# A change to a kernel

A Trainium2 kernel in Tile for eight cores. Each change is traced through the code before it is run; then its result is given, and at the end why.

## The inputs

From the reference program:

~~~python
kernel_name = 'mk_xattn_seq_d1_seqx_r2_07db13'
_drawn_inputs = setup_float32
def setup_float32(seed: int=0):
    np.random.seed(seed)
    _w = jnp.asarray
    def _rec_inputs():
        import jax
        import jax.numpy as jnp
        _rk = jax.random.key(0)
        x = -7.109e-05 + 0.9999 * jax.random.normal(jax.random.fold_in(_rk, 1), (8, 224, 512), jnp.float32)
        _lenS = 224 - jax.random.randint(jax.random.fold_in(_rk, 7), (8,), 0, max(1, 224 // 4) + 1, jnp.int32)
        _lenS2 = 750 - jax.random.randint(jax.random.fold_in(_rk, 8), (8,), 0, max(1, 750 // 4) + 1, jnp.int32)
        _ctx_1024P = jax.random.normal(jax.random.fold_in(_rk, 11), (8, 16, 512), jnp.float32)
        _ctx_1024c = jax.random.dirichlet(jax.random.fold_in(_rk, 511), 0.3 * jnp.ones((16,), jnp.float32), (8, 750))
        _ctx_1024t = jnp.einsum('bsk,bkd->bsd', _ctx_1024c, _ctx_1024P)
        _ctx_1024t = _ctx_1024t * jax.lax.rsqrt(jnp.mean(jnp.square(_ctx_1024t)) + 1e-12) * 0.953939
        ctx_1024 = -5.72187e-05 + 0.999849 * (_ctx_1024t + 0.3 * jax.random.normal(jax.random.fold_in(_rk, 611), (8, 750, 512), jnp.float32))
        return (x, ctx_1024)
    x, ctx_1024 = _rec_inputs()
    def _L0_xattn_setup():
        import jax, jax.numpy as jnp
        import numpy as np
        TOPK = 10
        NUM_HEADS = 16
        key = jax.random.key(0)
        ks = jax.random.split(key, 8)
        B, N, S, D = (32, 1024, 1024, 512)
        sc = 1.0 / np.sqrt(D)
        return {'base_hidden': jax.random.normal(ks[0], (B, N, D), jnp.float32), 'scaffold_hidden': jax.random.normal(ks[1], (B, S, D), jnp.float32), 'in_proj_w': jax.random.normal(ks[2], (3 * D, D), jnp.float32) * sc, 'in_proj_b': jax.random.normal(ks[3], (3 * D,), jnp.float32) * 0.02, 'out_w': jax.random.normal(ks[4], (D, D), jnp.float32) * sc, 'out_b': jax.random.normal(ks[5], (D,), jnp.float32) * 0.02, 'score_w': jax.random.normal(ks[6], (1, D), jnp.float32) * sc, 'score_b': jax.random.normal(ks[7], (1,), jnp.float32) * 0.02}
    _L0_xattn_all = _L0_xattn_setup()
    _L0_xattn_in = {k: v for k, v in _L0_xattn_all.items() if k in ('in_proj_w', 'in_proj_b', 'out_w', 'out_b', 'score_w', 'score_b')}
    del _L0_xattn_all
    return {'x': x, 'ctx_1024': ctx_1024, 'L0_xattn_in_proj_w': _L0_xattn_in['in_proj_w'], 'L0_xattn_in_proj_b': _L0_xattn_in['in_proj_b'], 'L0_xattn_out_w': _L0_xattn_in['out_w'], 'L0_xattn_out_b': _L0_xattn_in['out_b'], 'L0_xattn_score_w': _L0_xattn_in['score_w'], 'L0_xattn_score_b': _L0_xattn_in['score_b']}
def setup_float32(seed=0):
    import zlib
    import numpy as np
    out = dict(_drawn_inputs(seed))
    spreads = {}
    factors = {'L0_xattn_in_proj_b': 8.0, 'L0_xattn_out_b': 8.0}
    for name, (base, spread) in spreads.items():
        noise = np.random.default_rng([zlib.crc32(name.encode()), seed]).standard_normal(out[name].shape)
        drawn = base * np.exp(spread * noise) if base else spread * noise
        out[name] = jnp.asarray(drawn.astype(out[name].dtype))
    for name, factor in factors.items():
        out[name] = (out[name] * factor).astype(out[name].dtype)
    return out
def setup_inputs():
    return {k: jnp.asarray(v).astype(jnp.bfloat16) for k, v in setup_float32(0).items()}
~~~

## The kernel

This version passes the check below.

~~~python
import numpy as np
import concourse.bass as bass
import concourse.tile as tile
from concourse import mybir
BF = mybir.dt.bfloat16
F32 = mybir.dt.float32
U32 = mybir.dt.uint32
I32 = mybir.dt.int32
ALU = mybir.AluOpType
ACTF = mybir.ActivationFunctionType
AX = mybir.AxisListType
ET = mybir.EngineType
B, N, D, S, H, DH, K = 8, 224, 512, 750, 16, 32, 10
NT = 112
NC, KC = 6, 125
LIMIT = 1e17
def input_shard_spec():
    eight = ("core_a", "core_b", "hbm")
    return {"ctx_1024": (eight, None, None), "L0_xattn_out_w": (("core_a", "core_b"), "hbm")}
def kernel(tc, ins, outs):
    nc = tc.nc
    x, ctx = ins["x"], ins["ctx_1024"]
    w_in, b_in = ins["L0_xattn_in_proj_w"], ins["L0_xattn_in_proj_b"]
    w_out, b_out = ins["L0_xattn_out_w"], ins["L0_xattn_out_b"]
    w_sc = ins["L0_xattn_score_w"]
    out = outs[0]
    outf = out[:, :, :].rearrange("b n d -> (b n) d")
    scale = float(1.0 / np.sqrt(np.float32(DH)))
    v, a, pe, gp, sp = nc.vector, nc.scalar, nc.tensor, nc.gpsimd, nc.sync
    vcopy, acopy = v.tensor_copy, a.copy
    with tc.sbuf_pool(name="sb", bufs=1) as sb, tc.psum_pool(name="ps", bufs=8) as pp, tc.manual_schedule(
        engines={ET.PE, ET.DVE, ET.Activation, ET.SP, ET.Pool}
    ):
        def bank(shape, dt=F32, name="bank"):
            return pp.tile(shape, dt, name=name, tag="bank")
        x_sb = sb.tile([NT, 2, D], BF, name="x_sb")
        wq_sb = sb.tile([128, 4, D], BF, name="wq_sb")
        wv_sb = sb.tile([128, 256], BF, name="wv_sb")
        wo_sb = sb.tile([128, 256], BF, name="wo_sb")
        wk_sb = sb.tile([128, 4, D], BF, name="wk_sb")
        c_sb = sb.tile([KC, NC, D], BF, name="c_sb")
        ws_row = sb.tile([128, D], BF, name="ws_row")
        b12 = sb.tile([128, 128], BF, name="b12")
        bo_row = sb.tile([128, D], BF, name="bo_row")
        zt = sb.tile([128, 512], BF, name="zt")
        ident = sb.tile([128, 128], BF, name="ident")
        v.memset(b12[:], 0.0)
        v.memset(zt[:], 0.0)
        v.memset(ident[:], 0.0)
        gp.memset(ws_row[:], 0.0)
        onehot = sb.tile([NT, 2, 128], BF, name="onehot")
        gp.memset(onehot[:], 0.0)
        gp.dma_start(out=wo_sb[:], in_=w_out[:, :])
        gp.dma_start(out=b12[0:12, :], in_=b_in[:].rearrange("(o d) -> o d", o=12))
        v.memset(bo_row[:], 0.0)
        pid = sp.partition_id()
        c_d = ctx[0, :, :].rearrange("(k p) d -> p k d", p=KC)
        wk_d = w_in[D : 2 * D, :].rearrange("(c p) d -> p c d", p=128)
        x_d = x[bass.ds(pid, 1), :, :].rearrange("b (t p) d -> p (b t) d", p=NT)
        a.dma_start(out=c_sb[:, 0:2, :], in_=c_d[:, 0:2, :])
        a.dma_start(out=ws_row[0:1, :], in_=w_sc[:, :])
        for t in range(2):
            sp.dma_start(out=x_sb[:, t, :], in_=x_d[:, t, :])
        wq_d = w_in[0:D, :].rearrange("(c p) d -> p c d", p=128)
        for i in range(2):
            sp.dma_start(out=wq_sb[:, 2 * i : 2 * i + 2, :], in_=wq_d[:, 2 * i : 2 * i + 2, :])
        sp.dma_start(out=wv_sb[:], in_=w_in[bass.ds((pid // 2) * 128 + 2 * D, 128), bass.ds((pid % 2) * 256, 256)])
        sp.dma_start(out=c_sb[:, 2:3, :], in_=c_d[:, 2:3, :])
        sp.dma_start(out=c_sb[:, 3:5, :], in_=c_d[:, 3:5, :])
        sp.dma_start(out=wk_sb[:, 0:2, :], in_=wk_d[:, 0:2, :])
        sp.dma_start(out=c_sb[:, 5:6, :], in_=c_d[:, 5:6, :])
        sp.dma_start(out=wk_sb[:, 2:4, :], in_=wk_d[:, 2:4, :])
        xf = x[:, :, :].rearrange("b n d -> (b n) d")
        ones = sb.tile([1, 128], BF, name="ones")
        v.memset(ones[:], 1.0)
        onesb = sb.tile([128, 128], BF, name="onesb")
        v.memset(onesb[:], 1.0)
        oT = [sb.tile([128, 2, 128], BF, name=f"oT{h}") for h in range(2)]
        for h in range(2):
            v.memset(oT[h][:], 0.0)
        thr = sb.tile([NT, 2, N], F32, name="thr")
        v.memset(thr[:], -1e-37)
        seg = sb.tile([80, 7], F32, name="seg")
        v.memset(seg[:], float(N))
        hm = sb.tile([128, 4, K], F32, name="hm")
        v.memset(hm[:], 0.0)
        for j in range(4):
            v.memset(hm[32 * j : 32 * j + 32, j, :], scale)
        sel = sb.tile([128, 12, 40], BF, name="sel")
        v.memset(sel[:], 0.0)
        junk0 = sb.tile([1, 1], BF, name="junk0")
        a.activation(junk0[:], ones[:, 0:1], ACTF.Exp)
        gp.affine_select(out=ident[:], in_=ident[:], compare_op=ALU.not_equal, fill=1.0, base=0,
                         pattern=[[-1, 128]], channel_multiplier=1)
        identf = sb.tile([NT, NT], F32, name="identf")
        vcopy(identf[:], ident[:NT, :NT])
        for t in range(2):
            gp.affine_select(out=thr[:, t, :], in_=thr[:, t, :], compare_op=ALU.is_gt, fill=0.0, base=t * NT,
                             pattern=[[-1, N]], channel_multiplier=1)
        iota10 = sb.tile([NT, K], F32, name="iota10")
        gp.iota(iota10[:], pattern=[[1, K]], base=0, channel_multiplier=0, allow_small_or_imprecise_dtypes=True)
        rowid = sb.tile([NT, 2], BF, name="rowid")
        gp.iota(rowid[:], pattern=[[NT, 2]], base=0, channel_multiplier=1, allow_small_or_imprecise_dtypes=True)
        gp.affine_select(out=sel[:], in_=sel[:], compare_op=ALU.not_equal, fill=1.0, base=0,
                         pattern=[[-1, 12], [0, 40]], channel_multiplier=1)
        gp.affine_select(out=seg[:], in_=seg[:], compare_op=ALU.is_ge, fill=0.0, base=0,
                         pattern=[[-10, 7]], channel_multiplier=1)
        gp.dma_start(out=bo_row[0:1, :], in_=b_out[:].rearrange("(o d) -> o d", o=1))
        boff = sb.tile([80, 1], F32, name="boff")
        idx_b = sb.tile([80, 1], BF, name="idx_b")
        idx_i = sb.tile([70, 1], U32, name="idx_i")
        gate = sb.tile([1, 8], BF, name="gate")
        gate2 = sb.tile([1, 8], BF, name="gate2")
        def dummy(n, width=512):
            wt = bank([128, 512], name="warm")
            for _ in range(n):
                pe.matmul(wt[:, :width], lhsT=zt[:, 0:128], rhs=zt[:, :width], start=True, stop=True)
        def t_group(src, k, r):
            ps = bank([128, 4, 128], BF, name="tps")
            for c in range(4):
                pe.transpose(ps[:, c, :r], src[:r, k, c * 128 : (c + 1) * 128], ident[:r, :r])
            return ps
        cT = sb.tile([128, 4, S + 3], BF, name="cT")
        v.memset(cT[:, :, S : S + 3], 0.0)
        def c_group(k, eng):
            ps = t_group(c_sb, k, KC)
            eng(cT[:, :, k * KC : (k + 1) * KC], ps[:, :, :KC])
        wvo = sb.tile([128, 2, 2, 128], BF, name="wvo")
        wqT = sb.tile([128, 4, D], BF, name="wqT")
        w2T = sb.tile([128, 8, 2, 2, 128], BF, name="w2T")
        idx_mine = sb.tile([K, 1], F32, name="idx_mine")
        idx_all = sb.tile([80, 1], F32, name="idx_all")
        rows_all = sb.tile([80, D], BF, name="rows_all")
        mine = sb.tile([K, D], BF, name="mine")
        with tc.collective(replica_groups=[list(range(8))],
                           shared_outs=[idx_all[:], rows_all[:], w2T[:]], sems=3) as cc:
            dummy(5)
            dummy(1, 256)
            wps = bank([NT, D], name="wps")
            pe.matmul(wps[:], lhsT=onesb[:, :NT], rhs=ws_row[:], start=True, stop=True)
            c_group(0, acopy)
            c_group(1, acopy)
            dummy(1, 128)
            sval = sb.tile([NT, 2], F32, name="sval")
            rank = sb.tile([NT, 2, 2], F32, name="rank")
            less = sb.tile([NT, 2, K], F32, name="less")
            for t in range(2):
                junk = sb.tile([NT, D], F32, name=f"junka{t}")
                v.scalar_tensor_tensor(out=junk[:], in0=x_sb[:, t, :], scalar=1.0, in1=wps[:], op0=ALU.mult,
                                       op1=ALU.mult, accum_out=sval[:, t : t + 1])
            def wq_group(g, eng):
                ps = t_group(wq_sb, g, 128)
                eng(wqT[:, :, g * 128 : (g + 1) * 128], ps[:])
            for half in range(2):
                srow = bank([NT, NT], name="srow")
                pe.transpose(srow[:], sval[:, half : half + 1].to_broadcast([NT, NT]), identf[:])
                for t in range(2):
                    junk = sb.tile([NT, NT], F32, name=f"junkb{half}{t}")
                    v.scalar_tensor_tensor(out=junk[:], in0=srow[:], scalar=sval[:, t : t + 1],
                                           in1=thr[:, t, half * NT : (half + 1) * NT],
                                           op0=ALU.subtract, op1=ALU.is_gt, accum_out=rank[:, half, t : t + 1])
                if half == 0:
                    gp.tensor_tensor(out=less[:], in0=iota10[:].unsqueeze(1).to_broadcast([NT, 2, K]),
                                     in1=rank[:, 0, :].unsqueeze(2).to_broadcast([NT, 2, K]), op=ALU.subtract)
                    wq_group(0, acopy)
            wq_group(1, acopy)
            wq_group(2, acopy)
            v.tensor_tensor(out=onehot[:, :, :K], in0=less[:],
                            in1=rank[:, 1, :].unsqueeze(2).to_broadcast([NT, 2, K]), op=ALU.is_equal)
            wq_group(3, vcopy)
            pv = bank([128, 2, 2, 128], BF, name="pv")
            for i, src in enumerate((wv_sb, wo_sb)):
                for c in range(2):
                    pe.transpose(pv[:, i, c, :], src[:, c * 128 : (c + 1) * 128], ident[:])
            c_group(2, acopy)
            qps = [bank([128, 2, K], name="qps") for _ in range(2)]
            for h in range(2):
                pe.matmul(qps[h][:], lhsT=b12[:], rhs=sel[:, 2 * h : 2 * h + 2, :K], start=True, stop=False)
            xs_ps = bank([128, 4, K], name="xs_ps")
            for c in range(4):
                for t in range(2):
                    pe.matmul(xs_ps[:, c, :], lhsT=x_sb[:, t, c * 128 : (c + 1) * 128], rhs=onehot[:, t, :K],
                              start=(t == 0), stop=(t == 1))
            xsT = sb.tile([128, 4, K], BF, name="xsT")
            vcopy(xsT[:], xs_ps[:])
            ips = bank([K, 1], name="ips")
            for t in range(2):
                pe.matmul(ips[:], lhsT=onehot[:, t, :K], rhs=rowid[:, t : t + 1], start=(t == 0), stop=(t == 1))
            vcopy(idx_mine[:], ips[:])
            vcopy(wvo[:], pv[:])
            c_group(3, acopy)
            qbd = sb.tile([128, 4, 4, K], BF, name="qbd")
            for h in range(2):
                for gg in range(2):
                    g = 2 * h + gg
                    for c in range(4):
                        pe.matmul(qps[h][:, gg, :], lhsT=wqT[:, c, g * 128 : (g + 1) * 128], rhs=xsT[:, c, :],
                                  start=False, stop=(gg == 1 and c == 3))
                v.tensor_tensor(out=qbd[:, 2 * h : 2 * h + 2, :, :],
                                in0=qps[h][:].unsqueeze(2).to_broadcast([128, 2, 4, K]),
                                in1=hm[:].unsqueeze(1).to_broadcast([128, 2, 4, K]), op=ALU.mult)
            qk = sb.tile([128, 4, 160], BF, name="qk")
            tp4 = t_group(c_sb, 4, KC)
            def keyed(h):
                for i in range(2):
                    kps = bank([128, 2, 80], name="kps")
                    for c in (2 * i, 2 * i + 1):
                        for gg in range(2):
                            g = 2 * h + gg
                            pe.matmul(kps[:, c % 2, gg * 40 : gg * 40 + 40], lhsT=wk_sb[:, g, c * 128 : (c + 1) * 128],
                                      rhs=qbd[:, g, :, :], start=True, stop=True)
                    (vcopy if i == 0 else acopy)(qk[:, 2 * i : 2 * i + 2, h * 80 : h * 80 + 80], kps[:])
            keyed(0)
            acopy(cT[:, :, 4 * KC : 5 * KC], tp4[:, :, :KC])
            i0 = cc.remote_dma_broadcast_einops(idx_all[:], idx_mine[:], remote_sem=cc.sems[0],
                                                repeat="R q f -> S (R q) f")
            i1 = cc.remote_dma_broadcast_einops(w2T[:], wvo[:], remote_sem=cc.sems[1],
                                                repeat="R p i c f -> S p R i c f")
            gp.memset(gate[:], 0.0)
            sp.dma_start(out=gate2[:], in_=gate[:])
            sp.dma_start(out=outf[N:, :], in_=xf[N:, :], cond=(pid == 0))
            def seen(*tiles):
                for t in tiles:
                    sp.value_load(t.bitcast(I32))
            seen(wk_sb[0:1, 0, 0:2], c_sb[0:1, 5, 0:2], wk_sb[0:1, 2, 0:2], wo_sb[0:1, 0:2], b12[0:1, 0:2],
                 bo_row[0:1, 0:2], gate2[0:1, 0:2])
            c_group(5, vcopy)
            def open_project(fps, i):
                pe.matmul(fps[i][:].rearrange("p a b -> p (a b)"), lhsT=onesb[:],
                          rhs=bo_row[:, i * 256 : (i + 1) * 256], start=True, stop=False)
            fps = [bank([128, 2, 128], name="fps") for _ in range(2)]
            for i in range(2):
                open_project(fps, i)
            nots = sb.tile([NT, 2], F32, name="nots")
            xm = sb.tile([NT, 2, D], BF, name="xm")
            own = [sb.tile([NT, D], BF, name=f"own{t}") for t in range(2)]
            ohT = sb.tile([K, 2, NT], BF, name="ohT")
            gp.tensor_tensor(out=nots[:], in0=rank[:, 0, :], in1=rank[:, 1, :], op=ALU.add)
            gp.tensor_scalar(out=nots[:], in0=nots[:], scalar1=float(K), scalar2=None, op0=ALU.is_ge)
            for t in range(2):
                gp.tensor_scalar(out=xm[:, t, :], in0=x_sb[:, t, :], scalar1=nots[:, t : t + 1], scalar2=None,
                                 op0=ALU.mult)
            def logits(h, between={}):
                t = bank([128, NC, 80], name="Lt")
                for k in range(NC):
                    if k in between:
                        between[k]()
                    for c in range(4):
                        pe.matmul(t[:, k, :], lhsT=cT[:, c, k * KC : k * KC + 128],
                                  rhs=qk[:, c, h * 80 : (h + 1) * 80], start=(k == 0 and c == 0),
                                  stop=(k == NC - 1 and c == 3))
                return t
            pT = sb.tile([KC, NC, 160], BF, name="pT")
            uT = sb.tile([128, 4, 160], BF, name="uT")
            rB = sb.tile([128, 160], F32, name="rB")
            halves = [slice(0, 80), slice(80, 160)]
            def pairs(h):
                p2 = sb.tile([KC, NC // 2, 80], BF, name=f"p2{h}")
                v.tensor_tensor(out=p2[:], in0=pT[:, 0 : NC // 2, halves[h]], in1=pT[:, NC // 2 :, halves[h]], op=ALU.add)
                return p2
            def sums(s, src):
                dps = bank([128, s.stop - s.start], name="dps")
                n = len(src)
                for k in range(n):
                    pe.matmul(dps[:], lhsT=onesb[:KC, :], rhs=src[k], start=(k == 0), stop=(k == n - 1))
                v.reciprocal(rB[:, s], dps[:])
                return dps
            def attend(s, i, between=None):
                n = s.stop - s.start
                ups = bank([128, 2, n], name="ups")
                for c in (2 * i, 2 * i + 1):
                    for k in range(NC):
                        if between is not None and (c, k) == (2 * i, 2):
                            between()
                        pe.matmul(ups[:, c % 2, :], lhsT=c_sb[:, k, c * 128 : (c + 1) * 128], rhs=pT[:, k, s],
                                  start=(k == 0), stop=(k == NC - 1))
                def divide():
                    v.tensor_tensor(out=uT[:, 2 * i : 2 * i + 2, s], in0=ups[:],
                                    in1=rB[:, s].unsqueeze(1).to_broadcast([128, 2, n]), op=ALU.mult)
                return divide
            def open_heads(ops, h, gs):
                pe.matmul(ops[:, gs].rearrange("p g j q -> p g (j q)"), lhsT=b12[:],
                          rhs=sel[:, 8 + 2 * h + gs.start : 8 + 2 * h + gs.stop, :], start=True, stop=False)
            def heads(ops, h, todo, last):
                for gg, c in todo:
                    g = 2 * h + gg
                    pe.matmul(ops[:, gg, :, :], lhsT=w2T[:, 2 * g + c // 2, 0, c % 2, :],
                              rhs=uT[:, c, g * 40 : (g + 1) * 40], start=False, stop=((gg, c) == last))
            def diagonal(ops, h, gs, engines):
                done = []
                for j in range(4):
                    q = slice(32 * j, 32 * j + 32)
                    on = engines[j % len(engines)]
                    copy = on(oT[h][q, gs, :K], ops[q, gs, j, :])
                    for other, where in done:
                        if where is not on:
                            tc.declare_no_dep(copy.ins, other.ins, reason="other partitions")
                    done.append((copy, on))
            def project(fps, todo):
                for i, h, gg in todo:
                    pe.matmul(fps[i][:], lhsT=oT[h][:, gg, :],
                              rhs=w2T[:, bass.ds(4 * i + h, 2, step=2), 1, gg, :],
                              start=False, stop=(h == 1 and gg == 1))
            def rows(fps):
                for i in range(2):
                    acopy(mine[:, i * 256 : (i + 1) * 256], fps[i][:K].rearrange("p a b -> p (a b)"))
                psA = bank([128, 128], name="ownA")
                pe.matmul(psA[:], lhsT=ident[:NT, :], rhs=xm[:, 1, :128], start=True, stop=False)
                pe.matmul(own_ps[:], lhsT=ident[:NT, :], rhs=xm[:, 1, 128:], start=True, stop=False)
                for i in range(2):
                    part = slice(i * 256, (i + 1) * 256)
                    ps = bank([NT, 256], name="ownp")
                    pe.matmul(ps[:], lhsT=ohT[:, 0, :], rhs=mine[:, part], start=True, stop=True)
                    v.tensor_tensor(out=own[0][:, part], in0=ps[:], in1=xm[:, 0, part], op=ALU.add)
                    if i == 0:
                        pe.matmul(psA[:NT, :], lhsT=ohT[:, 1, :], rhs=mine[:, :128], start=False, stop=True)
                        pe.matmul(own_ps[:NT, :128], lhsT=ohT[:, 1, :], rhs=mine[:, 128:256], start=False,
                                  stop=False)
                    else:
                        pe.matmul(own_ps[:NT, 128:], lhsT=ohT[:, 1, :], rhs=mine[:, part], start=False, stop=True)
                vcopy(own[1][:, :128], psA[:NT, :])
                store.append(sp.dma_start(out=outf[0:NT, :], in_=own[0][:]))
            own_ps = bank([128, D - 128], name="ownB")
            store = []
            ext = sb.tile([1, 160], F32, name="ext")
            esum = sb.tile([1, 2], F32, name="esum")
            flag = sb.tile([1, 1], I32, name="flag")
            Lt = logits(0, {4: lambda: keyed(1)})
            a.activation(pT[:, :, 0:80], Lt[:KC], ACTF.Exp)
            Lt = logits(1)
            a.activation(pT[:, :, 80:160], Lt[:KC], ACTF.Exp)
            cc.wait_inc(cc.sems[0], i0, acquire=[idx_all[:]])
            cc.wait_inc(cc.sems[1], i1, acquire=[w2T[:]])
            seen(idx_all[0:1, :], w2T[0:1, 0, 0, 0, 0:2])
            v.tensor_reduce(out=boff[:], in_=seg[:], axis=AX.X, op=ALU.add)
            vcopy(idx_b[:], idx_all[:])
            p2 = [pairs(0), None]
            def extremes(h):
                v.scalar_tensor_tensor(out=ext[:, halves[h]], in0=den[h][0:1, :], scalar=1.0,
                                       in1=rB[0:1, halves[h]], op0=ALU.mult, op1=ALU.max, accum_out=esum[:, h : h + 1])
            den = [None, None]
            den[0] = sums(halves[0], [p2[0][:, k, :] for k in range(3)])
            p2[1] = pairs(1)
            attend(halves[0], 0)()
            d01 = attend(halves[0], 1)
            d01()
            def sums1():
                den[1] = sums(halves[1], [p2[1][:, k, :] for k in range(3)])
            d10 = attend(halves[1], 0, sums1)
            extremes(0)
            d10()
            ops0 = bank([128, 2, 4, K], name="ops")
            open_heads(ops0, 0, slice(0, 1))
            heads(ops0, 0, [(0, c) for c in range(4)], (0, 3))
            diagonal(ops0, 0, slice(0, 1), [acopy])
            late = attend(halves[1], 1)
            ohp = bank([128, 2, NT], BF, name="ohp")
            for t in range(2):
                pe.transpose(ohp[:, t, :], onehot[:, t, :], ident[:NT, :NT])
            open_heads(ops0, 0, slice(1, 2))
            heads(ops0, 0, [(1, c) for c in range(4)], (1, 3))
            diagonal(ops0, 0, slice(1, 2), [acopy])
            late()
            extremes(1)
            gp.tensor_scalar(out=flag[:], in0=esum[:, 0:1], scalar1=esum[:, 1:2], scalar2=LIMIT, op0=ALU.add,
                             op1=ALU.is_lt)
            ops1 = bank([128, 2, 4, K], name="ops")
            open_heads(ops1, 1, slice(0, 2))
            heads(ops1, 1, [(gg, c) for gg in range(2) for c in range(2)], None)
            project(fps, [(0, 0, 0)])
            heads(ops1, 1, [(gg, c) for gg in range(2) for c in (2, 3)], (1, 3))
            diagonal(ops1, 1, slice(0, 2), [vcopy, acopy])
            acopy(ohT[:], ohp[:K])
            project(fps, [(1, 0, 0), (0, 0, 1), (1, 0, 1)])
            shift = bank([70, 1], name="shift")
            pe.matmul(shift[:], lhsT=ident[:80, K:80], rhs=idx_b[:], start=True, stop=True)
            v.tensor_tensor(out=idx_i[:], in0=shift[:], in1=boff[:70, :], op=ALU.add)
            project(fps, [(0, 1, 0), (0, 1, 1), (1, 1, 0), (1, 1, 1)])
            rows(fps)
            safe = nc.values_load(flag[0:1, 0:1], min_val=0, max_val=1,
                                  skip_runtime_bounds_check_because="a comparison's result")
            with tc.If(safe == 0):
                mk = sb.tile([KC, 2, 160], F32, name="mk")
                mx = sb.tile([KC, 160], BF, name="mx")
                nmB = sb.tile([KC, 160], F32, name="nmB")
                Ls = sb.tile([KC, NC, 160], F32, name="Ls")
                Lts = []
                for b in range(2):
                    Lt = bank([128, 3, 160], name="Lt")
                    for k in range(3):
                        for c in range(4):
                            pe.matmul(Lt[:, k, :], lhsT=cT[:, c, (3 * b + k) * KC : (3 * b + k) * KC + 128],
                                      rhs=qk[:, c, :], start=(k == 0 and c == 0), stop=(k == 2 and c == 3))
                    v.tensor_reduce(out=mk[:, b, :], in_=Lt[:KC].rearrange("p k r -> p r k"), axis=AX.X, op=ALU.max)
                    Lts.append(Lt)
                v.tensor_tensor(out=mx[:], in0=mk[:, 0, :], in1=mk[:, 1, :], op=ALU.max)
                mB = bank([KC, 160], name="mB")
                for h, s in enumerate(halves):
                    nmx = sb.tile([80, 1], F32, name=f"nmx{h}")
                    dg = sb.tile([80, 80], BF, name=f"dg{h}")
                    mps = bank([80, KC], BF, name="mps")
                    pe.transpose(mps[:], mx[:, s], ident[:KC, :KC])
                    v.tensor_reduce(out=nmx[:], in_=mps[:], axis=AX.X, op=ALU.max, negate=True)
                    v.tensor_scalar(out=dg[:], in0=ident[:80, :80], scalar1=nmx[:], scalar2=None, op0=ALU.mult)
                    pe.matmul(mB[:, s], lhsT=onesb[:80, :KC], rhs=dg[:], start=True, stop=True)
                vcopy(nmB[:], mB[:])
                for b in range(2):
                    ks = slice(3 * b, 3 * b + 3)
                    v.tensor_tensor(out=Ls[:, ks, :], in0=Lts[b][:KC],
                                    in1=nmB[:].unsqueeze(1).to_broadcast([KC, 3, 160]), op=ALU.add)
                    a.activation(pT[:, ks, :], Ls[:, ks, :], ACTF.Exp)
                both = slice(0, 160)
                sums(both, [pT[:, k, :] for k in range(NC)])
                attend(both, 0)()
                attend(both, 1)()
                for h in range(2):
                    ops = bank([128, 2, 4, K], name="ops")
                    open_heads(ops, h, slice(0, 2))
                    heads(ops, h, [(gg, c) for gg in range(2) for c in range(4)], (1, 3))
                    diagonal(ops, h, slice(0, 2), [vcopy, acopy])
                fps = [bank([128, 2, 128], name="fps") for _ in range(2)]
                for i in range(2):
                    open_project(fps, i)
                project(fps, [(i, h, gg) for h in range(2) for gg in range(2) for i in range(2)])
                rows(fps)
            i3 = cc.remote_dma_broadcast_einops(rows_all[:], mine[:], remote_sem=cc.sems[2],
                                                repeat="R q f -> S (R q) f")
            cc.wait_inc(cc.sems[2], i3, acquire=[rows_all[:]])
            seen(rows_all[0:1, 0:2])
        scatter = gp.indirect_dma_start(out=outf, out_offset=bass.IndirectOffsetOnAxis(ap=idx_i[:, :1], axis=0),
                              in_=rows_all[K:80, :], in_offset=None)
        acopy(own[1][:, 128:], own_ps[:NT])
        store.append(a.dma_start(out=outf[NT:N, :], in_=own[1][:]))
        for t in range(3):
            tc.declare_no_dep(*((scatter.ins, store[t].ins) if t < 2 else (store[t].ins, scatter.ins)),
                              reason="the scattered rows belong to batches 1 to 7, the stored to batch 0")
~~~

## The check

Each version is built for the chip and then run in the instruction-level simulator with its race detector on. The run must end, and the outputs must be finite and agree with the reference within bounds. A version can fail by a data race, a semaphore race, a deadlock, NaN or inf, wrong values, a read of memory that it has not written, or a refusal by the build. The simulator fills memory that was never written with NaN and refuses most reads of bytes that still belong to an earlier tile. Tile gives a tile its slot at its first write; tiles of one tag take their slots in the order in which the code first writes them, while other ready work may be reordered; a deadlock over slots is found when the kernel is built. The race detector takes semaphore waits and drains, with what follows from them, as order. Queue order serves between TensorE's matmuls and transposes, except in the row-tile case below; on another engine it does not order a compute instruction's write after an earlier compute instruction's read, whatever the distance. It also counts as data races, when nothing orders them, two engines on one PSUM bank and 32-partition quadrant, reads included; two matmuls from different row tiles of one tiling mode into one bank and quadrant; and two Pool instructions in which different Q7 cores both read or both write the same 16 partitions, the cores being counted from each operand's start partition. A wait on an engine's compute instruction covers its earlier compute instructions. Most reads of SBUF or PSUM bytes last written under another tensor's name are refused, padding included.

## Change 1, to the kernel above

~~~diff
--- before.py
+++ after.py
@@ -264,19 +264,28 @@
                 for k in range(n):
                     pe.matmul(dps[:], lhsT=onesb[:KC, :], rhs=src[k], start=(k == 0), stop=(k == n - 1))
                 v.reciprocal(rB[:, s], dps[:])
-                return dps
-            def attend(s, i, between=None):
+            def column(h):
+                for k in range(NC // 2):
+                    pe.matmul(den[h][:80, 80:81], lhsT=p2[h][:, k, :], rhs=onesb[:KC, 0:1], start=(k == 0),
+                              stop=(k == NC // 2 - 1))
+            def invert(h):
+                v.reciprocal(rc[h][:], den[h][:80, 80:81])
+                v.tensor_scalar(out=dg2[h][:], in0=ident[:80, :80], scalar1=rc[h][:], scalar2=None, op0=ALU.mult)
+            def spread(h):
+                pe.matmul(den[h][:, :80], lhsT=onesb[:80, :], rhs=dg2[h][:], start=True, stop=True)
+                acopy(rB[:, halves[h]], den[h][:, :80])
+            def attend(s, i, by, between={}):
                 n = s.stop - s.start
                 ups = bank([128, 2, n], name="ups")
                 for c in (2 * i, 2 * i + 1):
                     for k in range(NC):
-                        if between is not None and (c, k) == (2 * i, 2):
-                            between()
+                        if (c - 2 * i, k) in between:
+                            between[c - 2 * i, k]()
                         pe.matmul(ups[:, c % 2, :], lhsT=c_sb[:, k, c * 128 : (c + 1) * 128], rhs=pT[:, k, s],
                                   start=(k == 0), stop=(k == NC - 1))
                 def divide():
                     v.tensor_tensor(out=uT[:, 2 * i : 2 * i + 2, s], in0=ups[:],
-                                    in1=rB[:, s].unsqueeze(1).to_broadcast([128, 2, n]), op=ALU.mult)
+                                    in1=by.unsqueeze(1).to_broadcast([128, 2, n]), op=ALU.mult)
                 return divide
             def open_heads(ops, h, gs):
                 pe.matmul(ops[:, gs].rearrange("p g j q -> p g (j q)"), lhsT=b12[:],
@@ -322,8 +331,9 @@
                 store.append(sp.dma_start(out=outf[0:NT, :], in_=own[0][:]))
             own_ps = bank([128, D - 128], name="ownB")
             store = []
-            ext = sb.tile([1, 160], F32, name="ext")
-            esum = sb.tile([1, 2], F32, name="esum")
+            ext = [sb.tile([80, 1], BF, name=f"ext{h}") for h in range(2)]
+            rc = [sb.tile([80, 1], F32, name=f"rc{h}") for h in range(2)]
+            dg2 = [sb.tile([80, 80], BF, name=f"dgr{h}") for h in range(2)]
             flag = sb.tile([1, 1], I32, name="flag")
             Lt = logits(0, {4: lambda: keyed(1)})
             a.activation(pT[:, :, 0:80], Lt[:KC], ACTF.Exp)
@@ -336,40 +346,40 @@
             vcopy(idx_b[:], idx_all[:])
             p2 = [pairs(0), None]
             def extremes(h):
-                v.scalar_tensor_tensor(out=ext[:, halves[h]], in0=den[h][0:1, :], scalar=1.0,
-                                       in1=rB[0:1, halves[h]], op0=ALU.mult, op1=ALU.max, accum_out=esum[:, h : h + 1])
-            den = [None, None]
-            den[0] = sums(halves[0], [p2[0][:, k, :] for k in range(3)])
+                v.tensor_tensor(out=ext[h][:], in0=den[h][:80, 80:81], in1=rc[h][:], op=ALU.max)
+            den = [bank([128, 82], name="den") for _ in range(2)]
+            by = [rB[:, halves[h]] for h in range(2)]
+            column(0)
+            invert(0)
             p2[1] = pairs(1)
-            attend(halves[0], 0)()
-            d01 = attend(halves[0], 1)
+            d00 = attend(halves[0], 0, by[0])
+            d01 = attend(halves[0], 1, by[0], {(0, 1): lambda: spread(0)})
+            d00()
+            d10 = attend(halves[1], 0, by[1], {(0, 0): lambda: column(1), (1, 4): lambda: spread(1)})
+            invert(1)
             d01()
-            def sums1():
-                den[1] = sums(halves[1], [p2[1][:, k, :] for k in range(3)])
-            d10 = attend(halves[1], 0, sums1)
             extremes(0)
             d10()
+            late = attend(halves[1], 1, by[1])
             ops0 = bank([128, 2, 4, K], name="ops")
-            open_heads(ops0, 0, slice(0, 1))
-            heads(ops0, 0, [(0, c) for c in range(4)], (0, 3))
-            diagonal(ops0, 0, slice(0, 1), [acopy])
-            late = attend(halves[1], 1)
+            for gg in range(2):
+                open_heads(ops0, 0, slice(gg, gg + 1))
+                heads(ops0, 0, [(gg, c) for c in range(4)], (gg, 3))
+                diagonal(ops0, 0, slice(gg, gg + 1), [acopy])
             ohp = bank([128, 2, NT], BF, name="ohp")
             for t in range(2):
                 pe.transpose(ohp[:, t, :], onehot[:, t, :], ident[:NT, :NT])
-            open_heads(ops0, 0, slice(1, 2))
-            heads(ops0, 0, [(1, c) for c in range(4)], (1, 3))
-            diagonal(ops0, 0, slice(1, 2), [acopy])
             late()
             extremes(1)
-            gp.tensor_scalar(out=flag[:], in0=esum[:, 0:1], scalar1=esum[:, 1:2], scalar2=LIMIT, op0=ALU.add,
-                             op1=ALU.is_lt)
             ops1 = bank([128, 2, 4, K], name="ops")
             open_heads(ops1, 1, slice(0, 2))
             heads(ops1, 1, [(gg, c) for gg in range(2) for c in range(2)], None)
             project(fps, [(0, 0, 0)])
+            for h in range(2):
+                pe.matmul(den[0][0:1, 81:82], lhsT=ext[h][:], rhs=onesb[:80, 0:1], start=(h == 0), stop=(h == 1))
             heads(ops1, 1, [(gg, c) for gg in range(2) for c in (2, 3)], (1, 3))
             diagonal(ops1, 1, slice(0, 2), [vcopy, acopy])
+            v.tensor_scalar(out=flag[:], in0=den[0][0:1, 81:82], scalar1=LIMIT, scalar2=None, op0=ALU.is_lt)
             acopy(ohT[:], ohp[:K])
             project(fps, [(1, 0, 0), (0, 0, 1), (1, 0, 1)])
             shift = bank([70, 1], name="shift")
@@ -411,8 +421,8 @@
                     a.activation(pT[:, ks, :], Ls[:, ks, :], ACTF.Exp)
                 both = slice(0, 160)
                 sums(both, [pT[:, k, :] for k in range(NC)])
-                attend(both, 0)()
-                attend(both, 1)()
+                attend(both, 0, rB[:])()
+                attend(both, 1, rB[:])()
                 for h in range(2):
                     ops = bank([128, 2, 4, K], name="ops")
                     open_heads(ops, h, slice(0, 2))
~~~

### Trace

**Step 1. The diff, hunk by hunk.**
- Hunk 1: `sums` loses its return. New are `column(h)` (den[h] column 80, partitions 0 to 79), `invert(h)` (rc[h], dg2[h]), `spread(h)` (den[h] columns 0 to 79, then rB by `acopy`). `attend` gets `by` and a `between` dictionary keyed by (c - 2i, k).
- Hunk 2: `ext` becomes two [80, 1] BF tiles, with `rc{h}` F32 [80, 1] and `dgr{h}` BF [80, 80] added. `esum` goes.
- Hunk 3: the new order of column, invert, spread and attend. den becomes two [128, 82] F32 banks of tag "bank". `late` moves before ops0, and the flag comes from den[0][0:1, 81:82] by a matmul and a VectorE comparison.
- Hunk 4: the `If` body passes `rB[:]` as `by`.

**Step 2. `column(0)` and `invert(0)`.**
`column(0)` runs k = 0, 1, 2 with lhsT `p2[0][:, k, :]` of [125, 80] and rhs `onesb[:KC, 0:1]` of [125, 1]. The output is [80, 1] in F32 at den[0] column 80, byte 320 of the bank. p2[0] was written by `p2 = [pairs(0), None]`, and onesb by a memset at the top. start is set at k = 0 only.
`invert(0)` reads `den[0][:80, 80:81]`, one PSUM input, and writes rc[0]. It then writes dg2[0] from `ident[:80, :80]` and rc[0], both in SBUF from partition 0. These operands suit VectorE.

**Step 3. `spread(0)`.**
Does spread(0) find dg2[0] written? The calls are, in code order, `column(0)`, `invert(0)`, `p2[1] = pairs(1)`, `d00 = attend(...)`, then `d01 = attend(halves[0], 1, by[0], {(0, 1): lambda: spread(0)})`. The lambda is run inside that last `attend`, at c = 2, k = 1, after `invert(0)` has been traced. So `pe.matmul(den[0][:, :80], lhsT=onesb[:80, :], rhs=dg2[0][:], ...)` depends on the VectorE write of dg2[0].
Its start=True clears the bits of the whole bank, as the Trainium skill's PSUM page says. The bits go and the data stays, so column 80 keeps its finished sum for `extremes(0)`. Then `acopy(rB[:, 0:80], ...)` is traced before `d00()` reads rB. The first half is ordered.

**Step 4. `column(1)` and `spread(1)`.**
The line is `d10 = attend(halves[1], 0, by[1], {(0, 0): lambda: column(1), (1, 4): lambda: spread(1)})`, and the line after it is `invert(1)`.
By hand, inside this call i = 0, so c runs over 0 and 1, and k over 0 to 5.
- First trip, c = 0, k = 0: key (0, 0) is present, and `column(1)` puts three matmuls into den[1] column 80. p2[1] was assigned earlier. The ups matmul follows.
- Middle trips, c = 0, k = 1 to 5 and c = 1, k = 0 to 3: ups matmuls only.
- c = 1, k = 4: key (1, 4) is present, and `between[c - 2 * i, k]()` calls `spread(1)`. That traces `pe.matmul(den[1][:, :80], lhsT=onesb[:80, :], rhs=dg2[1][:], start=True, stop=True)` and the `acopy` into rB[:, 80:160].
- Last trip, c = 1, k = 5: the final ups matmul. Only then does `attend` return `divide`.

Who has written dg2[1] when `spread(1)` is traced? The tile is created by `sb.tile([80, 80], BF, name=f"dgr{h}")`, without a write. The only writer is the second line of `invert(h)` with h = 1, and that call is the statement after the `attend` call. The `If` body's `dg{h}` tiles carry another name and come later in any case. So the matmul reads dg2[1] before any write to it exists in the code.

**Step 5. Could the order be mended by the dependency tracking?**
Dependencies come from tile accesses in the order traced. The read in `spread(1)` precedes the write in `invert(1)`, so the edge recorded can only make the write wait for the read. It cannot make the matmul wait for the value. The lambda does not defer either: `between` is called in the loop of `attend`, unlike `divide`, which is returned. With `ET.PE` and `ET.DVE` in `manual_schedule`, each queue keeps its code order as well.
Could the bytes have been written under that name before? The sb pool has bufs=1 and the name `dgr1` occurs nowhere else, so dg2[1] has no earlier contents. A tile gets its slot at its first write, so at that read it does not even have one. Either way the operand is memory never written. This happens on every core and every schedule, outside the `If`.

**Step 6. What would follow on the data.**
If the run went on, dg2[1] would hold NaN from the simulator's fill. den[1] columns 0 to 79, rB[:, 80:160], uT of the second half, and mine would all be NaN. That comes after the read itself.

**Step 7. Bank slots.**
Could the eight slots of tag "bank" jam first? Up to the fourth ups tile the long-lived ones are fps 0 and 1, den[0] and den[1]; with ups00, ups01, ups10 and ups11 that makes eight at most. d00, d01 and d10 are traced before ops0 needs a slot. Later, fps 0 and 1, den 0 and 1, ups11, ops0, ohp and ops1 are eight again, and `late()` and `extremes(1)` come ahead of ops1. own_ps is first written in `rows`, with den[1], ups11 and ops0 gone by then. No cycle is found.

**Step 8. The flag.**
`extremes(h)` writes ext[h] from den[h] column 80 and rc[h]: one PSUM and one SBUF input, with no accumulation. `extremes(0)` comes after `invert(0)`, and `extremes(1)` after `invert(1)`. The two flag matmuls accumulate [80, 1] by [80, 1] into den[0][0:1, 81:82], start at h = 0. VectorE reads the sum into flag before `values_load`. PE, ScalarE and VectorE accesses to den[0] are joined by tracked dependencies on the bank. This closes.

**Step 9. The `If` body.**
`sums(both, ...)` still writes rB through its own dps bank, and `attend(both, i, rB[:])` uses the default empty `between`, so no callback fires there.

**Step 10. Weighing.**
One fault stands: `spread(1)` is traced within the `attend` whose following statement, `invert(1)`, is the first writer of dg2[1]. It is certain on every schedule. The expected first failure is the read of an unwritten tile, reported by the builder or the simulator. NaN from that operand is the next most likely form, and a refusal by the build or a stall over the tile's missing slot is less likely.

Verdict before the run: it reads memory that it has not written, or goes out of bounds (chance of passing: 3 in 100).

### Result

The version read memory that it had not written, or went out of bounds.

~~~text
concourse.bass_interp.WorkerFailure: Worker process crashed during simulation: 1 (exit code 1), 2 (exit code 1), 3 (exit code 1), 4 (exit code 1), 5 (exit code 1), 6 (exit code 1), 7 (exit code 1), 8 (exit code 1)
Worker 1 raised RuntimeError: Attempt to read data for sbuf tensor dgr1_382 (id: 68) accessed memory that's uninitialized
(The other workers' errors are in this exception's `raised`, and on stderr.)
~~~

## Trying a fix

Step 4 found this: `dgr1_382` in worker 1's message is `dg2[1]`, named `dgr1`, read uninitialized by `spread(1)` at key (1, 4). With `spread(1)` left at that key, the repair must trace `invert(1)` after `column(1)` but before that key; key (0, 1) does so. Half 0 already has that order.

~~~diff
--- before.py
+++ after.py
@@ -356,6 +356,6 @@
             d01 = attend(halves[0], 1, by[0], {(0, 1): lambda: spread(0)})
             d00()
-            d10 = attend(halves[1], 0, by[1], {(0, 0): lambda: column(1), (1, 4): lambda: spread(1)})
-            invert(1)
+            d10 = attend(halves[1], 0, by[1], {(0, 0): lambda: column(1), (0, 1): lambda: invert(1),
+                                               (1, 4): lambda: spread(1)})
             d01()
             extremes(0)
~~~

The trace order becomes `column(1)`, `invert(1)`, `spread(1)`, so the matmul waits for a real write of `dg2[1]`. VectorE still runs `d00()`, `invert(1)`, `d01()` in that order, so no wait cycle appears, and the bank tiles stay at eight or fewer. What remains is what the crash hid: bfloat16 rounding of the reciprocals in `dg2`, and the new flag path through den[0] column 81. Both look sound. Chance of passing: 88 in 100.

The patched version passed the check.

The run confirms that tracing `invert(1)` at key (0, 1) closes the read; the forecast's remaining risks, the bfloat16 reciprocals and the flag through column 81, also stayed within the check (the patched version was not run on a chip). It is a cure: the write now precedes its reader, VectorE keeps its order, and the patch takes back no part of the change. Tracing it anywhere after `column(1)` and before key (1, 4) would give the same order to that read.

## Why change 1 failed

Dependencies follow the order in which the code makes its accesses, so a write traced after a read can only wait for that read. By the check's statement, a version can fail by a read of memory that it has not written. Before the change `sums` computed rB with `v.reciprocal(rB[:, s], dps[:])`, with no `dg2` in between, and `d10()` was called after it. A chip would be harmed too (not run): the matmul takes whatever bytes lie in that SBUF tile, and those reach `rB[:, 80:160]` and the second half of `uT`.

The trace in hindsight. Steps 4 and 5 decided it and hold: step 4 ran the loop to c = 1, k = 4 and set `spread(1)` against the next statement, and step 5 closed the escape through dependency tracking.

The result settles one doubt of steps 5 and 10: the build accepted the read before the write, and the simulator reported it as uninitialized memory rather than as a NaN or a stall over the slot. The patched version keeps the bank order of step 7 and the flag of step 8, so neither hid a second fault that this check reports.

To carry over. When a change passes callbacks that a loop calls at once while emitting instructions, list the resulting code order trip by trip, and check that each tile a callback reads has its writer earlier in that list, not in the statement after the call.
